# A change to a kernel

A Trainium2 kernel in Tile. Each change is traced through the code before it is run; then its result is given, and at the end why.

## The inputs

The reference program's inputs, by name, type and shape:

~~~text
x: float32 [6250, 128]
src: int32 [100000]
dst: int32 [100000]
edge_attr_64: float32 [100000, 64]
edge_weight1: float32 [100000, 1]
L0_gnn_W_w: float32 [128, 128]
L0_gnn_W_b: float32 [128]
L0_gnn_a_w: float32 [256, 1]
L0_gnn_a_b: float32 [1]
L1_gnn_u: float32 [64, 64]
L1_gnn_W1a: float32 [192, 128]
L1_gnn_b1a: float32 [128]
L1_gnn_W1b: float32 [128, 128]
L1_gnn_b1b: float32 [128]
L1_gnn_W2a: float32 [320, 128]
L1_gnn_b2a: float32 [128]
L1_gnn_W2b: float32 [128, 128]
L1_gnn_b2b: float32 [128]
L2_gnn_Wl1: float32 [128, 256]
L2_gnn_bl1: float32 [256]
L2_gnn_Wr1: float32 [128, 256]
L2_gnn_br1: float32 [256]
L2_gnn_We1: float32 [1, 256]
L2_gnn_att1: float32 [4, 64]
L2_gnn_cb1: float32 [256]
L2_gnn_bng1: float32 [256]
L2_gnn_bnb1: float32 [256]
L2_gnn_pa: float32 []
L2_gnn_Wl2: float32 [256, 128]
L2_gnn_bl2: float32 [128]
L2_gnn_Wr2: float32 [256, 128]
L2_gnn_br2: float32 [128]
L2_gnn_We2: float32 [1, 128]
L2_gnn_att2: float32 [1, 128]
L2_gnn_cb2: float32 [128]
L2_gnn_bng2: float32 [128]
L2_gnn_bnb2: float32 [128]
L2_gnn_skipW: float32 [128, 128]
L2_gnn_skipb: float32 [128]
L3_gnn_W1_in: float32 [256, 128]
L3_gnn_b1_in: float32 [128]
L3_gnn_W2_in: float32 [128, 128]
L3_gnn_b2_in: float32 [128]
L3_gnn_W1_hid: float32 [256, 128]
L3_gnn_b1_hid: float32 [128]
L3_gnn_W2_hid: float32 [128, 128]
L3_gnn_b2_hid: float32 [128]
L3_gnn_W1_out: float32 [256, 128]
L3_gnn_b1_out: float32 [128]
L3_gnn_W2_out: float32 [128, 128]
L3_gnn_b2_out: float32 [128]
~~~

## The kernel

This version passes the check below. Parts that the changes do not touch are left out, as marked.

~~~python
from contextlib import ExitStack
import concourse.bass as bass
import concourse.tile as tile
from concourse import mybir
from concourse._compat import with_exitstack
from concourse.masks import make_identity
F32 = mybir.dt.float32
BF = mybir.dt.bfloat16
I32 = mybir.dt.int32
AF = mybir.ActivationFunctionType
OP = mybir.AluOpType
AX = mybir.AxisListType
PSUM = bass.MemoryType.PSUM
DRAM = bass.MemoryType.DRAM
P = 128
N = 6250
NT = 49
NP = NT * P
# ... lines 19 to 24 stand in the diff
D = 128
HEADS = 4
# ... lines 27 to 39 stand in the diff
        return t
    def column(pool, src, n, name):
        t = pool.tile([n, 1], F32, name=name)
        nc.sync.dma_start(t, bass.AP(tensor=src.tensor, offset=src.offset, ap=[[1, n], [1, 1]]))
        return t
    def gather(dst, table, idx):
        nc.gpsimd.indirect_dma_start(
            out=dst, out_offset=None, in_=table,
            in_offset=bass.IndirectOffsetOnAxis(ap=idx, axis=0),
# ... lines 49 to 66 stand in the diff
    endS = const.tile([P, NT], I32, name="endS")
    endD = const.tile([P, NT], I32, name="endD")
    hasS = const.tile([P, NT], F32, name="hasS")
# ... lines 70 to 77 stand in the diff
            xs = x[:, 7 * g:7 * g + 7, :]
            mean = work.tile([P, 7], F32, name="mean")
            V.tensor_reduce(mean, xs, AX.X, OP.add)
            V.tensor_scalar(mean, mean, 1.0 / D, None, op0=OP.mult)
            xc = work.tile([P, 7, D], F32, name="xc")
            V.tensor_tensor(xc, xs, mean[:, :, None].to_broadcast([P, 7, D]), OP.subtract)
            sq = work.tile([P, 7, D], F32, name="sq")
            S.activation(sq, xc, AF.Square)
            var = work.tile([P, 7], F32, name="var")
            V.tensor_reduce(var, sq, AX.X, OP.add)
            V.tensor_scalar(var, var, 1.0 / D, LN_EPS, op0=OP.mult, op1=OP.add)
            S.activation(var, var, AF.Sqrt)
            V.reciprocal(var, var)
            V.scalar_tensor_tensor(h[:, 7 * g:7 * g + 7, :], xc, 0.0,
                                   var[:, :, None].to_broadcast([P, 7, D]),
                                   op0=OP.max, op1=OP.mult)
        return h
    def transposed(pool, psum, h, blocks=1):
        hT = pool.tile([P, blocks, NP], F32, name="hT")
        for b in range(blocks):
            for i0 in range(0, NT, 4):
                n = min(4, NT - i0)
                pt = psum.tile([P, 4, P], F32, name="pt")
                for j in range(n):
                    nc.tensor.transpose(pt[:, j, :], h[:, i0 + j, b * P:(b + 1) * P], ident)
                S.copy(hT[:, b, i0 * P:(i0 + n) * P], pt[:, :n, :].rearrange("f j n -> f (j n)"))
        return hT
    def project(work, psum, hT, w, bias, width, tables, blocks=1, keep=None):
        for i in range(NT):
            pp = psum.tile([P, 512], F32, name="pp")
            for b in range(blocks):
                nc.tensor.matmul(pp[:, :width], hT[:, b, i * P:(i + 1) * P], w[:, b, :],
                                 start=b == 0, stop=b == blocks - 1)
            if keep is None:
                ev = work.tile([P, width], F32, name="ev")
            else:
                ev = keep[:, i, :]
            V.tensor_tensor(ev, pp[:, :width], bias, OP.add)
            for t, c0, n in tables:
                nc.sync.dma_start(t[i * P:(i + 1) * P, :], ev[:, c0:c0 + n])
    def mask_tile(pool, src, s, name):
        t = pool.tile([P, SUP * 512], BF, name=name)
        nc.sync.dma_start(t, bass.AP(tensor=src.tensor, offset=src.offset + s * SUP * 512,
                                     ap=[[0, P], [1, SUP * 512]]))
        return t
    def rows_of(t, ch):
        return t.rearrange("(ch p c) f -> ch p (c f)", p=P, c=4)[ch]
    def store_rows(work, psum, sc, dst, ch):
        pb = psum.tile([P, 4, P], F32, name="pb")
        for c in range(4):
            nc.tensor.transpose(pb[:, c, :], slots(sc)[:, c, :], ident)
        row = work.tile([P, 4, P], F32, name="row")
        S.copy(row, pb)
        nc.sync.dma_start(rows_of(dst, ch), row.rearrange("p c f -> p (c f)"))
    with ExitStack() as st:
        srt = st.enter_context(tc.tile_pool(name="srt", bufs=1))
        T0 = dram.tile([NP, D], F32, name="T0")
        s_tab = srt.tile([P, NT], F32, name="s_tab")
        d_tab = srt.tile([P, NT], F32, name="d_tab")
        with ExitStack() as sn:
            big = sn.enter_context(tc.tile_pool(name="n0", bufs=1))
            work = sn.enter_context(tc.tile_pool(name="n0w", bufs=2))
            psum = sn.enter_context(tc.tile_pool(name="n0p", bufs=2, space=PSUM))
# ... lines 141 to 143 left out
            asrc = bcast_row(big, a["L0_gnn_a_w"][0:D, :], D, "asrc")
            adst = bcast_row(big, a["L0_gnn_a_w"][D:2 * D, :], D, "adst")
            h = ln_relu(big, work)
            hT = transposed(big, psum, h)
            project(work, psum, hT, w0, b0, D, [(T0, 0, D)], keep=h)
            for tab, row in ((s_tab, asrc), (d_tab, adst)):
                for g in range(NT // 7):
                    pr = work.tile([P, 7, D], F32, name="pr")
                    V.tensor_tensor(pr, h[:, 7 * g:7 * g + 7, :],
                                    row[:, None, :].to_broadcast([P, 7, D]), OP.mult)
                    V.tensor_reduce(tab[:, 7 * g:7 * g + 7], pr, AX.X, OP.add)
        src_i = srt.tile([P, TC], I32, name="src_i")
        dst_i = srt.tile([P, TC], I32, name="dst_i")
        wgt = srt.tile([P, TC], F32, name="wgt")
        nc.sync.dma_start(src_i, a["src"].rearrange("(p t) -> p t", t=TC))
        nc.sync.dma_start(dst_i, a["dst"].rearrange("(p t) -> p t", t=TC))
        nc.sync.dma_start(wgt, a["edge_weight1"].rearrange("(p t) o -> p (t o)", t=TC))
        tri_l = srt.tile([P, P], F32, name="tri_l")
        V.tensor_scalar(tri_l, iof, pid, None, op0=OP.is_lt)
        tri_u = srt.tile([P, P], F32, name="tri_u")
        V.tensor_scalar(tri_u, iof, pid, None, op0=OP.is_gt)
        recS = srt.tile([P, TC, 4], I32, name="recS")
        recD = srt.tile([P, TC, 4], I32, name="recD")
        posS = srt.tile([P, TC], I32, name="posS")
        posD = srt.tile([P, TC], I32, name="posD")
        posE = srt.tile([P, TC], I32, name="posE")
        e_s = srt.tile([P, TC], F32, name="e_s")
# ... lines 171 to 177 stand in the diff
                in_=src, in_offset=None,
            )
            tc.declare_no_dep(ins.ins, group=group, reason="each edge has a row of its own")
            tc.add_to_no_dep_group(group, ins.ins)
            members.append(ins)
        def after_all(ins, members):
            info = mybir.DependencyInfo(mybir.DependencyClass.Sync, mybir.DependencyReason.DATA)
            for m in members:
                tc.add_manual_dep(ins.ins, m.ins.name, info, reason="reads the scattered rows")
        def counting_sort(name, key_i, tab, e_out, pos, end, has, rcnt, each):
            with ExitStack() as ss:
                one = ss.enter_context(tc.tile_pool(name=f"so{name}", bufs=1))
                w = ss.enter_context(tc.tile_pool(name=f"sw{name}", bufs=3))
                hp = ss.enter_context(tc.tile_pool(name=f"sh{name}", bufs=8))
                ps = ss.enter_context(tc.tile_pool(name=f"sp{name}", bufs=1, space=PSUM))
                kf = one.tile([P, TC], F32, name="kf")
                lo = one.tile([P, TC], F32, name="lo")
                hi = one.tile([P, TC], F32, name="hi")
                ti = one.tile([P, TC], I32, name="ti")
                tj = one.tile([P, TC], I32, name="tj")
                V.tensor_copy(kf, key_i)
                V.tensor_scalar(ti, key_i, P - 1, None, op0=OP.bitwise_and)
                V.tensor_copy(lo, ti)
                V.tensor_scalar(tj, key_i, 7, None, op0=OP.logical_shift_right)
                V.tensor_copy(hi, tj)
                def onehots(t, n):
# ... lines 204 to 207 left out
                    oh = w.tile([P, n, NT], BF, name=f"oh{n}")
# ... lines 209 to 212 left out
                ph = ps.tile([P, NT], F32, name="ph")
                for g in range(TC // 8):
                    ol, oh = onehots(8 * g, 8)
# ... lines 216 to 231 left out
                last = one.tile([P, NT], F32, name="last")
# ... lines 233 to 241 left out
                for g in range(TC // 4):
                    t = 4 * g
                    ol, oh = onehots(t, 4)
# ... lines 245 to 252 left out
                    V.tensor_scalar(olt, lr, pid, None, op0=OP.is_equal)
                    same = w.tile([P, 4], F32, name="same")
                    for j in range(4):
                        scr = w.tile([P, P], BF, name="scr")
                        V.scalar_tensor_tensor(scr, kr[:, j, :], kf[:, t + j:t + j + 1], tri_l,
                                               op0=OP.is_equal, op1=OP.mult,
                                               accum_out=same[:, j:j + 1])
                    pd = ps.tile([P, 4, NT], F32, name="pd")
                    for j in range(4):
                        nc.tensor.matmul(pd[:, j, :], ol[:, j, :], oh[:, j, :], start=True,
                                         stop=True)
                    pe = ps.tile([P, 2, 4, NT], F32, name="pe")
# ... lines 265 to 267 left out
                        nc.tensor.matmul(pe[:, 0, j, :], olt[:, j, :], before, start=True,
                                         stop=True)
                        nxt = hp.tile([P, NT], F32, name="nxt")
                        V.tensor_tensor(nxt, before, pd[:, j, :], OP.add)
                        before = nxt
                    sel = w.tile([P, 2, 4, NT], F32, name="sel")
                    V.tensor_tensor(sel, pe, oh[:, None, :, :].to_broadcast([P, 2, 4, NT]), OP.mult)
                    got = w.tile([P, 2, 4], F32, name="got")
                    V.tensor_reduce(got, sel, AX.X, OP.add)
                    V.scalar_tensor_tensor(pos[:, t:t + 4], got[:, 0, :], 1.0, same, op0=OP.add,
                                           op1=OP.add)
# ... lines 279 to 288 stand in the diff
        cur = {}
        def move_dst(t):
            if t % 8 == 0:
                cur["ea"] = ea_pool.tile([P, 8, 64], F32, name="ea")
                nc.sync.dma_start(cur["ea"], ea_in[:, t:t + 8, :])
            V.tensor_scalar(posE[:, t:t + 4], posD[:, t:t + 4], -1.0, None, op0=OP.add)
# ... lines 295 to 301 stand in the diff
            ab = bcast_row(one, a["L0_gnn_a_b"], 1, "ab")
            e = one.tile([P, TC], F32, name="e")
            V.scalar_tensor_tensor(e, e_s, ab, e_d, op0=OP.add, op1=OP.add)
            V.scalar_tensor_tensor(e, e, 0.01, e, op0=OP.mult, op1=OP.max)
            pad = one.tile([P, TC], F32, name="pad")
            V.tensor_scalar(pad, src_i, float(N), -BIG, op0=OP.is_ge, op1=OP.mult)
            V.tensor_tensor(e, e, pad, OP.add)
            mx = one.tile([P, 1], F32, name="mx")
            V.tensor_reduce(mx, e, AX.X, OP.max)
            allmx = one.tile([P, 1], F32, name="allmx")
            nc.gpsimd.partition_all_reduce(allmx, mx, P, bass.bass_isa.ReduceOp.max)
            nmx = one.tile([P, 1], F32, name="nmx")
            V.tensor_scalar(nmx, allmx, -1.0, None, op0=OP.mult)
            sm = one.tile([P, 1], F32, name="sm")
            S.activation(e, e, AF.Exp, bias=nmx, scale=1.0, accum_out=sm)
            allsm = one.tile([P, 1], F32, name="allsm")
            nc.gpsimd.partition_all_reduce(allsm, sm, P, bass.bass_isa.ReduceOp.add)
            V.reciprocal(allsm, allsm)
            V.tensor_copy(recS[:, :, 0], src_i)
            V.tensor_copy(recS[:, :, 1], dst_i)
            V.tensor_scalar(recS[:, :, 2].bitcast(F32), e, allsm, None, op0=OP.mult)
            V.memset(recS[:, :, 3], 0)
        for t in range(TC):
            scatter(R4S, posS[:, t:t + 1], recS[:, t, :], "R4S", mem_s)
# ... lines 326 to 333 stand in the diff
                for k in range(2):
                    t = one.tile([P, TC, 4], I32, name=f"keys{k}")
                    ins = nc.sync.dma_start(
                        t.rearrange("p t w -> p (t w)"),
                        bass.AP(tensor=R.tensor, offset=R.offset + 4 * k,
                                ap=[[TC * 4, P], [1, TC * 4]]))
                    after_all(ins, mem)
                    halves.append(t)
                keep = one.tile([P, TC], BF, name="keep")
                V.tensor_tensor(keep, halves[0][:, :, 0], halves[1][:, :, 0], OP.is_equal)
                nc.sync.dma_start(keep_d.rearrange("(p t) -> p t", t=TC), keep)
                if neg_d is not None:
                    neg = one.tile([P, TC], BF, name="neg")
                    V.tensor_scalar(neg, keep, -1.0, BIG, op0=OP.add, op1=OP.mult)
                    nc.sync.dma_start(neg_d.rearrange("(p t) -> p t", t=TC), neg)
    def load_records(t, R, mem):
        ins = nc.sync.dma_start(
            t.rearrange("p (ch c) w -> p ch (c w)", c=4),
# ... lines 352 to 358 stand in the diff
        return resD[:, 4 * ch + c, 0:1]
    A0 = dram.tile([EP, D], F32, name="A0")
    with ExitStack() as st:
        one = st.enter_context(tc.tile_pool(name="l0", bufs=1))
        w = st.enter_context(tc.tile_pool(name="l0w", bufs=3))
        gp = st.enter_context(tc.tile_pool(name="l0g", bufs=6))
        ps = st.enter_context(tc.tile_pool(name="l0p", bufs=2, space=PSUM))
        resS = one.tile([P, CH * 4, 4], I32, name="resS")
        load_records(resS, R4S, mem_s)
        att = resS.bitcast(F32)
        prev = None
        for ch in range(CH):
            if ch % SUP == 0:
                mk = mask_tile(w, keepS_d, ch // SUP, "mk")
            g = gp.tile([P, 4, D], F32, name="g")
            for c in range(4):
                gather(g[:, c, :], T0, resS[:, 4 * ch + c, 1:2])
            V.tensor_tensor(g, g, att[:, 4 * ch:4 * ch + 4, 2:3].to_broadcast([P, 4, D]), OP.mult)
            pt = ps.tile([P, 4, P], F32, name="pt")
            for c in range(4):
                nc.tensor.transpose(pt[:, c, :], g[:, c, :], ident)
            z = w.tile([P, 512], F32, name="z")
            S.copy(slots(z), pt)
            sc = w.tile([P, 512], F32, name="sc")
            k0 = (ch % SUP) * 512
            V.tensor_tensor_scan(sc, mk[:, k0:k0 + 512], z,
                                 0.0 if prev is None else prev[:, 511:512], OP.mult, OP.add)
            prev = sc
            store_rows(w, ps, sc, A0, ch)
        for i in range(NT):
            g = gp.tile([P, D], F32, name="gn")
# ... lines 390 to 394 left out
    with ExitStack() as st:
        one = st.enter_context(tc.tile_pool(name="l1", bufs=1))
# ... lines 397 to 400 left out
        wb = one.tile([P, D], F32, name="wb")
# ... lines 402 to 413 left out
        with ExitStack() as sn:
            work = sn.enter_context(tc.tile_pool(name="l1n", bufs=2))
            psum = sn.enter_context(tc.tile_pool(name="l1q", bufs=2, space=PSUM))
            h = ln_relu(work, work)
            hT = transposed(one, psum, h)
            project(work, psum, hT, wa, b1a, D, [(T1, 0, D)])
        with ExitStack() as se:
            w = se.enter_context(tc.tile_pool(name="l1w", bufs=3))
            gp = se.enter_context(tc.tile_pool(name="l1g", bufs=6))
            ps = se.enter_context(tc.tile_pool(name="l1p", bufs=2, space=PSUM))
            prev = None
            for ch in range(CH):
                if ch % SUP == 0:
                    mk = mask_tile(w, keepD_d, ch // SUP, "mk")
# ... lines 428 to 438 left out
                pz = ps.tile([P, 4, P], F32, name="pz")
# ... lines 440 to 445 left out
                sc = w.tile([P, 512], F32, name="sc")
                k0 = (ch % SUP) * 512
                V.tensor_tensor_scan(sc, mk[:, k0:k0 + 512], z,
                                     0.0 if prev is None else prev[:, 511:512], OP.mult, OP.add)
                prev = sc
                store_rows(w, ps, sc, A1, ch)
        with ExitStack() as sn:
            w = sn.enter_context(tc.tile_pool(name="l1m", bufs=4))
            ps = sn.enter_context(tc.tile_pool(name="l1r", bufs=2, space=PSUM))
            pu = ps.tile([P, 512], F32, name="py")
            nc.tensor.matmul(pu[:, 0:1], w2u, u0, start=True, stop=True)
            cst = one.tile([P, 1], F32, name="cst")
            V.tensor_tensor(cst, pu[:, 0:1], b2a, OP.add)
            for i in range(NT):
# ... lines 460 to 473 left out
                pz = ps.tile([P, P], F32, name="pz")
# ... lines 475 to 479 left out
                py = ps.tile([P, 512], F32, name="py")
# ... lines 481 to 513 left out
    def attention_pass(name, TL, TR, we, att, heads, dst, width):
        blocks = 2 if heads > 1 else 1
        F = blocks * P
        with ExitStack() as se:
            one = se.enter_context(tc.tile_pool(name=f"{name}o", bufs=1))
            w = se.enter_context(tc.tile_pool(name=f"{name}w", bufs=2))
            gp = se.enter_context(tc.tile_pool(name=f"{name}g", bufs=3))
            ps = se.enter_context(tc.tile_pool(name=f"{name}p", bufs=2, space=PSUM))
# ... lines 522 to 524 left out
            if heads > 1:
# ... lines 526 to 529 left out
                for b in range(blocks):
                    col = column(one, att[2 * b:2 * b + 2, :], P, f"col{b}")
                    for k in range(2):
                        hd = 2 * b + k
                        rows = slice(64 * k, 64 * k + 64)
# ... lines 535 to 540 left out
            else:
                col = column(one, att, P, "col")
# ... lines 543 to 548 left out
            for ch in range(CH):
                if ch % SUP == 0:
                    mk = mask_tile(w, negD_d, ch // SUP, "mk")
                neg = mk[:, (ch % SUP) * 512:(ch % SUP) * 512 + 512]
# ... lines 553 to 566 left out
                    px = ps.tile([P, 4, P], F32, name="pt")
# ... lines 568 to 570 left out
                    pq = ps.tile([P, 4, P], F32, name="pt")
# ... lines 572 to 598 left out
                row = w.tile([P, 4, width], F32, name="row")
                for b in range(blocks):
                    if heads > 1:
                        rb = ps.tile([P, 512], F32, name="ps")
                        pb = ps.tile([P, 512], F32, name="ps")
                        nc.tensor.matmul(pb, sel[:, b, :], p, start=True, stop=True)
                        nc.tensor.matmul(rb, sel[:, b, :], r, start=True, stop=True)
                    else:
                        rb, pb = r, p
# ... lines 608 to 613 left out
                    pk = ps.tile([P, 4, P], F32, name="pb")
# ... lines 615 to 617 left out
                pk = ps.tile([P, 4, P], F32, name="pb")
# ... lines 619 to 644 left out
    with ExitStack() as sn:
        big = sn.enter_context(tc.tile_pool(name="l2n", bufs=1))
        work = sn.enter_context(tc.tile_pool(name="l2m", bufs=2))
        psum = sn.enter_context(tc.tile_pool(name="l2q", bufs=2, space=PSUM))
# ... lines 649 to 652 left out
        for k, nm in ((0, "L2_gnn_bl1"), (1, "L2_gnn_br1")):
# ... lines 654 to 660 left out
        hT = transposed(big, psum, h)
        project(work, psum, hT, wlr, blr, 2 * F1, [(TL1, 0, F1), (TR1, F1, F1)])
        for i in range(NT):
            pp = psum.tile([P, 512], F32, name="pp")
# ... lines 665 to 669 left out
    with ExitStack() as sn:
        big = sn.enter_context(tc.tile_pool(name="l3n", bufs=1))
        work = sn.enter_context(tc.tile_pool(name="l3m", bufs=2))
        psum = sn.enter_context(tc.tile_pool(name="l3q", bufs=2, space=PSUM))
# ... lines 674 to 676 left out
        pa = bcast_row(big, a["L2_gnn_pa"], 1, "pa")
# ... lines 678 to 681 left out
        for k, nm in ((0, "L2_gnn_bl2"), (1, "L2_gnn_br2")):
            nc.sync.dma_start(blr[:, k * D:(k + 1) * D],
                              bass.AP(tensor=a[nm].tensor, offset=a[nm].offset,
                                      ap=[[0, P], [1, D]]))
        y = big.tile([P, NT, F1], F32, name="y")
        attention_nodes(work, A2A, W2A, F1, HEADS, cb, y)
        batch_norm_prelu(work, psum, y, F1, bg, bb, pa)
        yT = transposed(big, psum, y, blocks=2)
        project(work, psum, yT, wlr, blr, 2 * D, [(TL2, 0, D), (TR2, D, D)], blocks=2)
    attention_pass("gb", TL2, TR2, a["L2_gnn_We2"], a["L2_gnn_att2"], 1, A2B, W2B)
    with ExitStack() as sn:
        big = sn.enter_context(tc.tile_pool(name="l4n", bufs=1))
        work = sn.enter_context(tc.tile_pool(name="l4m", bufs=2))
        psum = sn.enter_context(tc.tile_pool(name="l4q", bufs=2, space=PSUM))
        cb = bcast_row(big, a["L2_gnn_cb2"], D, "cb")
        bg = bcast_row(big, a["L2_gnn_bng2"], D, "bg")
        bb = bcast_row(big, a["L2_gnn_bnb2"], D, "bb")
        pa = bcast_row(big, a["L2_gnn_pa"], 1, "pa")
        y = big.tile([P, NT, D], F32, name="y")
        attention_nodes(work, A2B, W2B, D, 1, cb, y)
        batch_norm_prelu(work, psum, y, D, bg, bb, pa)
# ... lines 703 to 773 stand in the diff
    out = np.full((rows, *v.shape[1:]), fill, v.dtype)
    out[:len(v)] = v
    return out
def kernel(**inputs):
    import numpy as np
    import concourse.bacc as bacc
    from concourse.bass_utils import run_bass_kernel_spmd
    nc = bacc.Bacc("TRN2", target_bir_lowering=False, num_devices=1)
    arrays, args = {}, {}
    for name, v in inputs.items():
        v = np.asarray(v)
        if name == "x":
            v = _padded(v, NP, 0)
        elif name in _EDGES:
            v = _padded(v, EP, _EDGES[name])
# ... lines 789 to 793 left out
    with tile.TileContext(nc) as tc:
# ... lines 795 to 797 left out
~~~

## The check

Each version is built for the chip and then run in the instruction-level simulator with its race detector on. The run must end, and the outputs must be finite and agree with the reference within bounds. A version can fail by a data race, a semaphore race, a deadlock, NaN or inf, wrong values, a read of memory that it has not written, or a refusal by the build. The simulator fills memory that was never written with NaN and refuses most reads of bytes that still belong to an earlier tile. Tile gives a tile its slot at its first write; tiles of one tag take their slots in the order in which the code first writes them, while other ready work may be reordered; a deadlock over slots is found when the kernel is built. The race detector takes semaphore waits and drains, with what follows from them, as order. Queue order serves between TensorE's matmuls and transposes, except in the row-tile case below; on another engine it does not order a compute instruction's write after an earlier compute instruction's read, whatever the distance. It also counts as data races, when nothing orders them, two engines on one PSUM bank and 32-partition quadrant, reads included; two matmuls from different row tiles of one tiling mode into one bank and quadrant; and two Pool instructions in which different Q7 cores both read or both write the same 16 partitions, the cores being counted from each operand's start partition. A wait on an engine's compute instruction covers its earlier compute instructions. Most reads of SBUF or PSUM bytes last written under another tensor's name are refused, padding included.

## Change 1, to the kernel above

~~~diff
--- before.py
+++ after.py
@@ -19,6 +19,7 @@
 TAIL = N - (NT - 1) * P
 E = 100000
 TC = 784
+TR = 782
 EP = TC * P
 CH = EP // 512
 SUP = 4
@@ -27,13 +28,110 @@
 BIG = 3.0e38
 LN_EPS = 1e-5
 BN_EPS = 1e-5
+WIN = 128
+def window(k):
+    return min(max(32 * k - 64, 0), NP - WIN)
 @with_exitstack
 def tile_gnn_stack(ctx: ExitStack, tc: tile.TileContext, a: dict, out: bass.AP):
     nc = tc.nc
     V = nc.vector
+    const = ctx.enter_context(tc.tile_pool(name="shared", bufs=1))
+    ident = const.tile([P, P], F32, name="ident")
+    make_identity(nc, ident)
+    iof = const.tile([P, P], F32, name="iof")
+    nc.gpsimd.iota(iof, pattern=[[1, P]], base=0, channel_multiplier=0,
+                   allow_small_or_imprecise_dtypes=True)
+    pid = const.tile([P, 1], F32, name="pid")
+    nc.gpsimd.iota(pid, pattern=[[0, 1]], base=0, channel_multiplier=1,
+                   allow_small_or_imprecise_dtypes=True)
+    ones = const.tile([P, P], F32, name="ones")
+    V.memset(ones, 1.0)
+    ones_tail = const.tile([P, P], F32, name="ones_tail")
+    V.tensor_scalar(ones_tail, pid.to_broadcast([P, P]), float(TAIL), None, op0=OP.is_lt)
+    srcE = const.tile([P, TC], I32, name="srcE")
+    endE = const.tile([P, TC], F32, name="endE")
+    sh = dict(ident=ident, iof=iof, pid=pid, ones=ones, ones_tail=ones_tail, srcE=srcE, endE=endE)
+    dram = ctx.enter_context(tc.tile_pool(name="shared_d", bufs=1, space=DRAM))
+    for nm in ("dw_d", "neg_d", "keep_d"):
+        sh[nm] = dram.tile([256 + EP], BF, name=nm)
+    R = EP // 1024
+    flag = const.tile([P, 1], I32, name="flag")
+    with ExitStack() as st:
+        one = st.enter_context(tc.tile_pool(name="pre", bufs=1))
+        ps = st.enter_context(tc.tile_pool(name="prep", bufs=2, space=PSUM))
+        d_i = one.tile([R, 1024], I32, name="d_i")
+        nc.sync.dma_start(d_i, a["dst"].rearrange("(r j) -> r j", j=1024))
+        s_i = one.tile([R, 1024], I32, name="s_i")
+        nc.scalar.dma_start(s_i, a["src"].rearrange("(r j) -> r j", j=1024))
+        edge_i = one.tile([R, 2], I32, name="edge_i")
+        V.memset(edge_i[:, 0:1], -1)
+        V.memset(edge_i[:, 1:2], 1 << 20)
+        dcol = bass.AP(tensor=a["dst"].tensor, offset=a["dst"].offset + 1023,
+                       ap=[[1024, R - 1], [1, 1]])
+        nc.sync.dma_start(edge_i[1:R, 0:1], dcol)
+        dcol = bass.AP(tensor=a["dst"].tensor, offset=a["dst"].offset + 1024,
+                       ap=[[1024, R - 1], [1, 1]])
+        nc.sync.dma_start(edge_i[0:R - 1, 1:2], dcol)
+        dx = one.tile([R, 1026], F32, name="dx")
+        V.tensor_copy(dx[:, 1:1025], d_i)
+        V.tensor_copy(dx[:, 0:1], edge_i[:, 0:1])
+        V.tensor_copy(dx[:, 1025:1026], edge_i[:, 1:2])
+        wb = one.tile([R, 3], F32, name="wb")
+        nc.gpsimd.iota(wb, pattern=[[32, 3]], base=-64, channel_multiplier=64,
+                       allow_small_or_imprecise_dtypes=True)
+        V.tensor_scalar(wb, wb, 0.0, float(NP - WIN), op0=OP.max, op1=OP.min)
+        dw = one.tile([R, 1024], F32, name="dw")
+        for j, (lo, hi) in enumerate(((0, 256), (256, 768), (768, 1024))):
+            V.tensor_scalar(dw[:, lo:hi], dx[:, 1 + lo:1 + hi], wb[:, j:j + 1], None,
+                            op0=OP.subtract)
+        step = one.tile([R, 1025], F32, name="step")
+        V.tensor_tensor(step, dx[:, 1:1026], dx[:, 0:1025], OP.subtract)
+        ext = one.tile([R, 3], F32, name="ext")
+        V.tensor_reduce(ext[:, 0:1], step, AX.X, OP.min)
+        V.tensor_reduce(ext[:, 1:2], dw, AX.X, OP.min)
+        V.tensor_reduce(ext[:, 2:3], dw, AX.X, OP.max)
+        V.tensor_scalar(ext[:, 0:2], ext[:, 0:2], 0.0, None, op0=OP.is_lt)
+        V.tensor_scalar(ext[:, 2:3], ext[:, 2:3], float(WIN - 1), None, op0=OP.is_gt)
+        bad = one.tile([R, 1], F32, name="bad")
+        V.tensor_reduce(bad, ext, AX.X, OP.add)
+        pf = ps.tile([P, 1], F32, name="pf")
+        nc.tensor.matmul(pf, ones[:R, :], bad, start=True, stop=True)
+        V.tensor_copy(flag, pf)
+        keep = one.tile([R, 1024], BF, name="keep")
+        V.tensor_scalar(keep, step[:, 0:1024], 0.0, None, op0=OP.is_equal)
+        neg = one.tile([R, 1024], BF, name="neg")
+        V.tensor_scalar(neg, keep, -1.0, BIG, op0=OP.add, op1=OP.mult)
+        dwb = one.tile([R, 1024], BF, name="dwb")
+        V.tensor_copy(dwb, dw)
+        for src, nm in ((dwb, "dw_d"), (neg, "neg_d"), (keep, "keep_d")):
+            nc.sync.dma_start(sh[nm][256:256 + EP].rearrange("(r j) -> r j", j=1024), src)
+        last = one.tile([R, 1024], F32, name="last")
+        V.tensor_scalar(last, step[:, 1:1025], 0.0, None, op0=OP.is_gt)
+        V.scalar_tensor_tensor(last, dw, 1.0, last, op0=OP.add, op1=OP.mult)
+        V.tensor_scalar(last, last, -1.0, None, op0=OP.add)
+        sf = one.tile([R, 1024], F32, name="sf")
+        V.tensor_copy(sf, s_i)
+        for nat, col in ((last, endE), (sf, srcE)):
+            for h in range(2):
+                pt = ps.tile([P, 4, P], F32, name="pt")
+                for j in range(4):
+                    q = 4 * h + j
+                    nc.tensor.transpose(pt[:, j, :R], nat[:, q * P:(q + 1) * P], ident[:R, :R])
+                V.tensor_copy(col.rearrange("p (r j) -> p j r", j=8)[:, 4 * h:4 * h + 4, :],
+                              pt[:, :, :R])
+    far = nc.values_load(flag[0:1, 0:1], min_val=0, max_val=3 * R)
+    with tc.If(far == 0) as cond:
+        stack(tc, a, out, sh, True)
+    with cond.Else():
+        stack(tc, a, out, sh, False)
+@with_exitstack
+def stack(ctx: ExitStack, tc: tile.TileContext, a: dict, out: bass.AP, sh: dict, fast: bool):
+    nc = tc.nc
+    V = nc.vector
     S = nc.scalar
-    const = ctx.enter_context(tc.tile_pool(name="const", bufs=1))
-    dram = ctx.enter_context(tc.tile_pool(name="dram", bufs=1, space=DRAM))
+    tag = "f" if fast else "g"
+    const = ctx.enter_context(tc.tile_pool(name=f"{tag}const", bufs=1))
+    dram = ctx.enter_context(tc.tile_pool(name=f"{tag}dram", bufs=1, space=DRAM))
     def bcast_row(pool, src, n, name):
         t = pool.tile([P, n], F32, name=name)
         nc.sync.dma_start(t, bass.AP(tensor=src.tensor, offset=src.offset, ap=[[0, P], [1, n]]))
@@ -49,18 +147,8 @@
         )
     def slots(t):
         return t.rearrange("f (p c) -> f c p", c=4)
-    ident = const.tile([P, P], F32, name="ident")
-    make_identity(nc, ident)
-    iof = const.tile([P, P], F32, name="iof")
-    nc.gpsimd.iota(iof, pattern=[[1, P]], base=0, channel_multiplier=0,
-                   allow_small_or_imprecise_dtypes=True)
-    pid = const.tile([P, 1], F32, name="pid")
-    nc.gpsimd.iota(pid, pattern=[[0, 1]], base=0, channel_multiplier=1,
-                   allow_small_or_imprecise_dtypes=True)
-    ones = const.tile([P, P], F32, name="ones")
-    V.memset(ones, 1.0)
-    ones_tail = const.tile([P, P], F32, name="ones_tail")
-    V.tensor_scalar(ones_tail, pid.to_broadcast([P, P]), float(TAIL), None, op0=OP.is_lt)
+    ident, iof, pid = sh["ident"], sh["iof"], sh["pid"]
+    ones, ones_tail = sh["ones"], sh["ones_tail"]
     x = const.tile([P, NT, D], F32, name="x")
     nc.sync.dma_start(x, a["x"].rearrange("(i p) f -> p i f", p=P))
     resD = const.tile([P, CH * 4, 4], I32, name="resD")
@@ -70,8 +158,11 @@
     hasD = const.tile([P, NT], F32, name="hasD")
     rcntD = const.tile([P, NT], F32, name="rcntD")
     keepS_d = dram.tile([EP], BF, name="keepS_d")
-    keepD_d = dram.tile([EP], BF, name="keepD_d")
-    negD_d = dram.tile([EP], BF, name="negD_d")
+    if fast:
+        keepD_d, negD_d = sh["keep_d"][256:256 + EP], sh["neg_d"][256:256 + EP]
+    else:
+        keepD_d = dram.tile([EP], BF, name="keepD_d")
+        negD_d = dram.tile([EP], BF, name="negD_d")
     def ln_relu(pool, work):
         h = pool.tile([P, NT, D], F32, name="h")
         for g in range(NT // 7):
@@ -171,7 +262,7 @@
         e_d = srt.tile([P, TC], F32, name="e_d")
         R4S = dram.tile([EP + 1, 4], I32, name="R4S")
         R4D = dram.tile([EP + 1, 4], I32, name="R4D")
-        EAD = dram.tile([EP, 64], F32, name="EAD")
+        EAD = a["edge_attr_64"] if fast else dram.tile([EP, 64], F32, name="EAD")
         def scatter(dst, idx, src, group, members):
             ins = nc.gpsimd.indirect_dma_start(
                 out=dst, out_offset=bass.IndirectOffsetOnAxis(ap=idx, axis=0),
@@ -279,10 +370,11 @@
                     V.tensor_copy(e_out[:, t:t + 4], got[:, 1, :])
                     if each is not None:
                         each(t)
-        V.tensor_copy(recD[:, :, 0], dst_i)
-        V.tensor_copy(recD[:, :, 1], src_i)
-        V.tensor_copy(recD[:, :, 2].bitcast(F32), wgt)
-        V.memset(recD[:, :, 3], 0)
+        if not fast:
+            V.tensor_copy(recD[:, :, 0], dst_i)
+            V.tensor_copy(recD[:, :, 1], src_i)
+            V.tensor_copy(recD[:, :, 2].bitcast(F32), wgt)
+            V.memset(recD[:, :, 3], 0)
         ea_pool = st.enter_context(tc.tile_pool(name="ea", bufs=3))
         ea_in = a["edge_attr_64"].rearrange("(p t) f -> p t f", t=TC)
         mem_d, mem_e, mem_s = [], [], []
@@ -295,7 +387,8 @@
             for j in range(4):
                 scatter(R4D, posD[:, t + j:t + j + 1], recD[:, t + j, :], "R4D", mem_d)
                 scatter(EAD, posE[:, t + j:t + j + 1], cur["ea"][:, (t + j) % 8, :], "EAD", mem_e)
-        counting_sort("d", dst_i, d_tab, e_d, posD, endD, hasD, rcntD, move_dst)
+        counting_sort("d", dst_i, d_tab, e_d, posD, endD, hasD, rcntD,
+                      None if fast else move_dst)
         counting_sort("s", src_i, s_tab, e_s, posS, endS, hasS, None, None)
         with ExitStack() as sa:
             one = sa.enter_context(tc.tile_pool(name="att", bufs=1))
@@ -326,8 +419,10 @@
         neg1 = srt.tile([1, 4], I32, name="neg1")
         V.memset(neg1, -1)
         with tc.tile_pool(name="msk", bufs=1) as one:
-            for R, mem, keep_d, neg_d in ((R4D, mem_d, keepD_d, negD_d),
-                                          (R4S, mem_s, keepS_d, None)):
+            orders = [(R4S, mem_s, keepS_d, None)]
+            if not fast:
+                orders.insert(0, (R4D, mem_d, keepD_d, negD_d))
+            for R, mem, keep_d, neg_d in orders:
                 ins = nc.sync.dma_start(R[0:1, :], neg1)
                 mem.append(ins)
                 halves = []
@@ -352,7 +447,17 @@
             bass.AP(tensor=R.tensor, offset=R.offset + 4,
                     ap=[[16, P], [4 * 512, CH], [1, 16]]))
         after_all(ins, mem)
-    load_records(resD, R4D, mem_d)
+    if fast:
+        for w, nm in enumerate(("dst", "src", "edge_weight1")):
+            words = resD.bitcast(F32) if w == 2 else resD
+            v = a[nm] if w < 2 else a[nm].rearrange("e o -> (e o)")
+            with tc.tile_pool(name=f"fl{w}", bufs=1) as one:
+                t = one.tile([P, CH * 4], F32 if w == 2 else I32, name="t")
+                nc.sync.dma_start(t.rearrange("p (ch c) -> p ch c", c=4),
+                                  v.rearrange("(ch p c) -> p ch c", p=P, c=4))
+                V.tensor_copy(words[:, :, w], t)
+    else:
+        load_records(resD, R4D, mem_d)
     def src_of(ch, c):
         return resD[:, 4 * ch + c, 1:2]
     def dst_of(ch, c):
@@ -703,71 +808,223 @@
         for k in range(NT // 7):
             V.tensor_tensor(x[:, 7 * k:7 * k + 7, :], x[:, 7 * k:7 * k + 7, :],
                             y[:, 7 * k:7 * k + 7, :], OP.add)
-    feat = const.tile([P, NT, D], F32, name="feat")
-    for conv, nm in enumerate(("in", "hid", "out")):
-        TA = dram.tile([NP, D], F32, name=f"TA{conv}")
-        TB = dram.tile([NP, D], F32, name=f"TB{conv}")
-        A3 = dram.tile([EP, D], F32, name=f"A3{conv}")
-        with ExitStack() as st:
-            one = st.enter_context(tc.tile_pool(name=f"e{conv}", bufs=1))
-            top = one.tile([P, D], F32, name="top")
-            nc.sync.dma_start(top, a[f"L3_gnn_W1_{nm}"][0:D, :])
-            wab = one.tile([P, 1, 2 * D], F32, name="wab")
-            nc.sync.dma_start(wab[:, 0, D:], a[f"L3_gnn_W1_{nm}"][D:2 * D, :])
-            V.tensor_tensor(wab[:, 0, :D], top, wab[:, 0, D:], OP.subtract)
-            bab = one.tile([P, 2 * D], F32, name="bab")
-            V.memset(bab[:, D:], 0.0)
-            b1 = a[f"L3_gnn_b1_{nm}"]
-            nc.sync.dma_start(bab[:, :D], bass.AP(tensor=b1.tensor, offset=b1.offset,
-                                                  ap=[[0, P], [1, D]]))
-            wo = one.tile([P, D], F32, name="wo")
-            nc.sync.dma_start(wo, a[f"L3_gnn_W2_{nm}"])
-            bo = bcast_row(one, a[f"L3_gnn_b2_{nm}"], D, "bo")
-            with ExitStack() as sn:
-                work = sn.enter_context(tc.tile_pool(name=f"e{conv}n", bufs=2))
-                psum = sn.enter_context(tc.tile_pool(name=f"e{conv}q", bufs=2, space=PSUM))
-                h = ln_relu(work, work) if conv == 0 else feat
-                hT = transposed(work, psum, h)
-                project(work, psum, hT, wab, bab, 2 * D, [(TA, 0, D), (TB, D, D)])
-            w = st.enter_context(tc.tile_pool(name=f"e{conv}w", bufs=3))
-            gp = st.enter_context(tc.tile_pool(name=f"e{conv}g", bufs=4))
-            ps = st.enter_context(tc.tile_pool(name=f"e{conv}p", bufs=2, space=PSUM))
-            prev = None
-            for ch in range(CH):
-                if ch % SUP == 0:
-                    mk = mask_tile(w, negD_d, ch // SUP, "mk")
-                ga = gp.tile([P, 4, D], F32, name="ga")
-                gb = gp.tile([P, 4, D], F32, name="gb")
-                for c in range(4):
-                    gather(ga[:, c, :], TA, dst_of(ch, c))
-                    gather(gb[:, c, :], TB, src_of(ch, c))
-                V.tensor_tensor(ga, ga, gb, OP.add)
-                pt = ps.tile([P, 4, P], F32, name="pt")
-                for c in range(4):
-                    nc.tensor.transpose(pt[:, c, :], ga[:, c, :], ident)
-                z = w.tile([P, 512], F32, name="z")
-                S.activation(slots(z), pt, AF.Relu)
-                pz = ps.tile([P, 512], F32, name="pz")
-                nc.tensor.matmul(pz, wo, z, start=True, stop=True)
-                sc = w.tile([P, 512], F32, name="sc")
-                k0 = (ch % SUP) * 512
-                V.tensor_tensor_scan(sc, mk[:, k0:k0 + 512], pz,
-                                     0.0 if prev is None else prev[:, 511:512], OP.add, OP.max)
-                prev = sc
-                store_rows(w, ps, sc, A3, ch)
-            for i in range(NT):
-                g = gp.tile([P, D], F32, name="gn")
-                gather(g, A3, endD[:, i:i + 1])
-                V.tensor_tensor(g, g, bo, OP.add)
-                if conv < 2:
-                    V.tensor_scalar(feat[:, i, :], g, hasD[:, i:i + 1], 0.0, op0=OP.mult,
-                                    op1=OP.max)
-                else:
-                    V.scalar_tensor_tensor(x[:, i, :], g, hasD[:, i:i + 1], x[:, i, :],
-                                           op0=OP.mult, op1=OP.add)
+    def general_convs():
+        feat = const.tile([P, NT, D], F32, name="feat")
+        for conv, nm in enumerate(("in", "hid", "out")):
+            TA = dram.tile([NP, D], F32, name=f"TA{conv}")
+            TB = dram.tile([NP, D], F32, name=f"TB{conv}")
+            A3 = dram.tile([EP, D], F32, name=f"A3{conv}")
+            with ExitStack() as st:
+                one = st.enter_context(tc.tile_pool(name=f"e{conv}", bufs=1))
+                top = one.tile([P, D], F32, name="top")
+                nc.sync.dma_start(top, a[f"L3_gnn_W1_{nm}"][0:D, :])
+                wab = one.tile([P, 1, 2 * D], F32, name="wab")
+                nc.sync.dma_start(wab[:, 0, D:], a[f"L3_gnn_W1_{nm}"][D:2 * D, :])
+                V.tensor_tensor(wab[:, 0, :D], top, wab[:, 0, D:], OP.subtract)
+                bab = one.tile([P, 2 * D], F32, name="bab")
+                V.memset(bab[:, D:], 0.0)
+                b1 = a[f"L3_gnn_b1_{nm}"]
+                nc.sync.dma_start(bab[:, :D], bass.AP(tensor=b1.tensor, offset=b1.offset,
+                                                      ap=[[0, P], [1, D]]))
+                wo = one.tile([P, D], F32, name="wo")
+                nc.sync.dma_start(wo, a[f"L3_gnn_W2_{nm}"])
+                bo = bcast_row(one, a[f"L3_gnn_b2_{nm}"], D, "bo")
+                with ExitStack() as sn:
+                    work = sn.enter_context(tc.tile_pool(name=f"e{conv}n", bufs=2))
+                    psum = sn.enter_context(tc.tile_pool(name=f"e{conv}q", bufs=2, space=PSUM))
+                    h = ln_relu(work, work) if conv == 0 else feat
+                    hT = transposed(work, psum, h)
+                    project(work, psum, hT, wab, bab, 2 * D, [(TA, 0, D), (TB, D, D)])
+                w = st.enter_context(tc.tile_pool(name=f"e{conv}w", bufs=3))
+                gp = st.enter_context(tc.tile_pool(name=f"e{conv}g", bufs=4))
+                ps = st.enter_context(tc.tile_pool(name=f"e{conv}p", bufs=2, space=PSUM))
+                prev = None
+                for ch in range(CH):
+                    if ch % SUP == 0:
+                        mk = mask_tile(w, negD_d, ch // SUP, "mk")
+                    ga = gp.tile([P, 4, D], F32, name="ga")
+                    gb = gp.tile([P, 4, D], F32, name="gb")
+                    for c in range(4):
+                        gather(ga[:, c, :], TA, dst_of(ch, c))
+                        gather(gb[:, c, :], TB, src_of(ch, c))
+                    V.tensor_tensor(ga, ga, gb, OP.add)
+                    pt = ps.tile([P, 4, P], F32, name="pt")
+                    for c in range(4):
+                        nc.tensor.transpose(pt[:, c, :], ga[:, c, :], ident)
+                    z = w.tile([P, 512], F32, name="z")
+                    S.activation(slots(z), pt, AF.Relu)
+                    pz = ps.tile([P, 512], F32, name="pz")
+                    nc.tensor.matmul(pz, wo, z, start=True, stop=True)
+                    sc = w.tile([P, 512], F32, name="sc")
+                    k0 = (ch % SUP) * 512
+                    V.tensor_tensor_scan(sc, mk[:, k0:k0 + 512], pz,
+                                         0.0 if prev is None else prev[:, 511:512], OP.add, OP.max)
+                    prev = sc
+                    store_rows(w, ps, sc, A3, ch)
+                for i in range(NT):
+                    g = gp.tile([P, D], F32, name="gn")
+                    gather(g, A3, endD[:, i:i + 1])
+                    V.tensor_tensor(g, g, bo, OP.add)
+                    if conv < 2:
+                        V.tensor_scalar(feat[:, i, :], g, hasD[:, i:i + 1], 0.0, op0=OP.mult,
+                                        op1=OP.max)
+                    else:
+                        V.scalar_tensor_tensor(x[:, i, :], g, hasD[:, i:i + 1], x[:, i, :],
+                                               op0=OP.mult, op1=OP.add)
+    if fast:
+        edge_convs(tc, a, x, hasD, sh, ln_relu, transposed, project, bcast_row, column, gather)
+    else:
+        general_convs()
     nc.sync.dma_start(out[0:(NT - 1) * P, :].rearrange("(i p) f -> p i f", p=P),
                       x[:, 0:NT - 1, :])
     nc.sync.dma_start(out[(NT - 1) * P:N, :], x[0:TAIL, NT - 1, :])
+@with_exitstack
+def edge_convs(ctx, tc, a, x, hasD, sh, ln_relu, transposed, project, bcast_row, column, gather):
+    nc = tc.nc
+    V, S = nc.vector, nc.scalar
+    ident, iof, pid, srcE, endE = (sh[k] for k in ("ident", "iof", "pid", "srcE", "endE"))
+    cst = ctx.enter_context(tc.tile_pool(name="ec", bufs=1))
+    dram = ctx.enter_context(tc.tile_pool(name="ecd", bufs=1, space=DRAM))
+    names = ("in", "hid", "out")
+    TA = [dram.tile([NP, D], F32, name=f"TA{c}") for c in range(3)]
+    TB = [dram.tile([NP, D], F32, name=f"TB{c}") for c in range(3)]
+    hrow_d = dram.tile([NP], F32, name="hrow_d")
+    hrow = cst.tile([P, NP], BF, name="hrow")
+    with ExitStack() as st:
+        w = st.enter_context(tc.tile_pool(name="ech", bufs=1))
+        ps = st.enter_context(tc.tile_pool(name="echp", bufs=1, space=PSUM))
+        ph = ps.tile([NT, P], F32, name="ph")
+        nc.tensor.transpose(ph, hasD, ident)
+        hs = w.tile([NT, P], F32, name="hs")
+        V.tensor_copy(hs, ph)
+        nc.sync.dma_start(hrow_d.rearrange("(i p) -> i p", p=P), hs)
+        hb = bcast_row(w, hrow_d, NP, "hb")
+        V.tensor_copy(hrow, hb)
+    wab, bab, wo, bo = [], [], [], []
+    for c, nm in enumerate(names):
+        top = cst.tile([P, D], F32, name=f"top{c}")
+        nc.sync.dma_start(top, a[f"L3_gnn_W1_{nm}"][0:D, :])
+        t = cst.tile([P, 1, 2 * D], F32, name=f"wab{c}")
+        nc.sync.dma_start(t[:, 0, D:], a[f"L3_gnn_W1_{nm}"][D:2 * D, :])
+        V.tensor_tensor(t[:, 0, :D], top, t[:, 0, D:], OP.subtract)
+        wab.append(t)
+        t = cst.tile([P, 2 * D], F32, name=f"bab{c}")
+        V.memset(t[:, D:], 0.0)
+        b1 = a[f"L3_gnn_b1_{nm}"]
+        nc.sync.dma_start(t[:, :D], bass.AP(tensor=b1.tensor, offset=b1.offset,
+                                            ap=[[0, P], [1, D]]))
+        bab.append(t)
+        t = cst.tile([P, D], F32, name=f"wo{c}")
+        nc.sync.dma_start(t, a[f"L3_gnn_W2_{nm}"])
+        wo.append(t)
+        bo.append(column(cst, a[f"L3_gnn_b2_{nm}"], D, f"bo{c}"))
+    with ExitStack() as sn:
+        work = sn.enter_context(tc.tile_pool(name="ecn", bufs=2))
+        psum = sn.enter_context(tc.tile_pool(name="ecq", bufs=2, space=PSUM))
+        h = ln_relu(work, work)
+        hT = transposed(work, psum, h)
+        project(work, psum, hT, wab[0], bab[0], 2 * D, [(TA[0], 0, D), (TB[0], D, D)])
+    w = ctx.enter_context(tc.tile_pool(name="ecw", bufs=3))
+    gp = ctx.enter_context(tc.tile_pool(name="ecg", bufs=6))
+    ap = ctx.enter_context(tc.tile_pool(name="eca", bufs=2))
+    ps = ctx.enter_context(tc.tile_pool(name="ecp", bufs=2, space=PSUM))
+    p1 = ctx.enter_context(tc.tile_pool(name="ec1", bufs=1, space=PSUM))
+    for conv in range(3):
+        agg = ap.tile([P, NP], F32, name="agg")
+        nc.gpsimd.memset(agg, 0.0)
+        masks, live = {}, {}
+        carry = [None]
+        def rows(src, s, name):
+            t = gp.tile([P, SUP * 512], BF, name=name, bufs=3)
+            c0 = 256 if s == 0 else 0
+            nc.sync.dma_start(t[:, c0:], bass.AP(tensor=src.tensor,
+                                                 offset=src.offset + s * SUP * 512 + c0,
+                                                 ap=[[0, P], [1, SUP * 512 - c0]]))
+            return t
+        def spread(k):
+            if k % SUP == 0:
+                masks[k // SUP] = (rows(sh["dw_d"], k // SUP, "dwr"),
+                                   rows(sh["neg_d"], k // SUP, "ngr"))
+            c0 = 2 if k == 0 else 0
+            k0 = (k % SUP) * 512
+            gb = gp.tile([P, 4, D], F32, name="gb")
+            for c in range(c0, 4):
+                t = 4 * k - 2 + c
+                gather(gb[:, c, :], TB[conv], srcE[:, t:t + 1])
+            wr = gp.tile([P, D], F32, name="wr")
+            nc.sync.dma_start(wr, TA[conv][window(k):window(k) + WIN, :])
+            oh = w.tile([P, 512], F32, name="oh")
+            V.tensor_scalar(oh[:, c0 * P:], masks[k // SUP][0][:, k0 + c0 * P:k0 + 512], pid, None,
+                            op0=OP.is_equal)
+            pt = ps.tile([P, 512], F32, name="pt")
+            nc.tensor.matmul(pt[:, c0 * P:], wr, oh[:, c0 * P:], start=True, stop=False)
+            for c in range(c0, 4):
+                nc.tensor.matmul(pt[:, c * P:(c + 1) * P], gb[:, c, :], ident, start=False,
+                                 stop=c == 3)
+            z = w.tile([P, 512], F32, name="z")
+            S.activation(z[:, c0 * P:], pt[:, c0 * P:], AF.Relu)
+            live[k] = z
+        def scan(k):
+            c0 = 256 if k == 0 else 0
+            k0 = (k % SUP) * 512
+            z = live.pop(k)
+            pz = ps.tile([P, 512], F32, name="pz")
+            nc.tensor.matmul(pz[:, c0:], wo[conv], z[:, c0:], start=True, stop=True)
+            sc = w.tile([P, 512], F32, name="sc")
+            V.tensor_tensor_scan(sc[:, c0:], masks[k // SUP][1][:, k0 + c0:k0 + 512], pz[:, c0:],
+                                 0.0 if carry[0] is None else carry[0][:, 511:512],
+                                 OP.add, OP.max)
+            carry[0] = sc
+            live[k] = sc
+        def back(k):
+            c0 = 2 if k == 0 else 0
+            sc = live.pop(k)
+            pb = ps.tile([P, 4, P], F32, name="pb", bufs=1)
+            for c in range(c0, 4):
+                nc.tensor.transpose(pb[:, c, :], sc[:, c * P:(c + 1) * P], ident)
+            row = w.tile([P, 4, P], F32, name="row")
+            S.copy(row[:, c0:, :], pb[:, c0:, :])
+            en = w.tile([P, 4, P], F32, name="en")
+            for c in range(c0, 4):
+                t = 4 * k - 2 + c
+                V.tensor_scalar(en[:, c, :], iof, endE[:, t:t + 1], None, op0=OP.is_equal)
+            live[k] = (row, en)
+        def select(k):
+            c0 = 2 if k == 0 else 0
+            row, en = live.pop(k)
+            pa = p1.tile([P, P], F32, name="pa", bufs=2)
+            for c in range(c0, 4):
+                nc.tensor.matmul(pa, row[:, c, :], en[:, c, :], start=c == c0, stop=c == 3)
+            aw = agg[:, window(k):window(k) + WIN]
+            V.tensor_tensor(aw, aw, pa, OP.add)
+        def finish(i):
+            n = slice(i * P, (i + 1) * P)
+            f = w.tile([P, P], F32, name="f")
+            V.scalar_tensor_tensor(f, agg[:, n], bo[conv], hrow[:, n], op0=OP.add, op1=OP.mult)
+            pp = p1.tile([P, 2 * D], F32, name="pp")
+            if conv < 2:
+                S.activation(f, f, AF.Relu)
+                nc.tensor.matmul(pp, f, wab[conv + 1][:, 0, :], start=True, stop=True)
+                ev = w.tile([P, 2 * D], F32, name="ev")
+                V.tensor_tensor(ev, pp, bab[conv + 1], OP.add)
+                nc.scalar.dma_start(TA[conv + 1][n, :], ev[:, :D])
+                nc.scalar.dma_start(TB[conv + 1][n, :], ev[:, D:])
+            else:
+                nc.tensor.transpose(pp[:, :P], f, ident)
+                V.tensor_tensor(x[:, i, :], x[:, i, :], pp[:, :P], OP.add)
+        done = 0
+        for k in range(CH + 3):
+            if k < CH:
+                spread(k)
+            if 0 <= k - 1 < CH:
+                scan(k - 1)
+            if 0 <= k - 2 < CH:
+                back(k - 2)
+            if 0 <= k - 3:
+                select(k - 3)
+                while done < NT and (k - 3 == CH - 1 or (done + 1) * P <= window(k - 2)):
+                    finish(done)
+                    done += 1
 _EDGES = {"src": N, "dst": N, "edge_attr_64": 0, "edge_weight1": 0}
 def _padded(v, rows, fill):
     import numpy as np
~~~

### Trace

1. The hunks in order.
 - Constants: `TR`, `WIN`, `window(k)`.
 - New preamble: pool "shared" (`ident` to `endE`, `flag`), DRAM `dw_d`, `neg_d`, `keep_d` of 256+EP elements, pools "pre" and "prep", then `tc.If(far == 0)` with `stack` in each branch.
 - Inside `stack`: `keepD_d` and `negD_d` become slices at 256; `EAD` becomes the input; `recD`, `move_dst` and the R4D mask work run only when not fast; `resD` is filled from `dst`, `src` and the weights.
 - The old convolution loop moves into `general_convs`.
 - New `edge_convs`: pools ec, ecd, ech, echp, ecn, ecq, ecw, ecg, eca, ecp, ec1.

2. Sizes: EP = 784·128 = 100352, CH = 196, R = 98, so 98·1024 = EP and 98·8 = 784 columns. NP = 6272 and the largest window base is 6144.

3. Does `edge_i` have every cell written? The memsets fill both columns over 98 rows. The DMAs then write rows 1..97 of column 0 from dst[1024r-1] and rows 0..96 of column 1 from dst[1024(r+1)]. Row 0 keeps -1 and row 97 keeps 2^20. `dx` gets columns 1..1024, 0 and 1025, which is all 1026. `step` reads shifted slices of 1025. Complete.

4. Do the window bases match? `spread(k)` covers edges 512k-256 to 512k+255. In row r, offsets 0..255 belong to k=2r, 256..767 to 2r+1, and 768..1023 to 2r+2. Their bases 32k-64 are 64r-64, 64r-32 and 64r. The iota gives -64 + 64r + 32j, clamped to 0..6144. For r=0 all are 0. For r=97 they are 6144, 6144 and 6144 after clamping, and padding node 6250 becomes 106. They match `window(k)`.

5. Could unsuitable input reach the fast branch? `ext` holds the least step, the least dw and the greatest dw, each turned into 0 or 1. `bad` is at most 3 per row and the ones-matmul sums 98 partitions, so 294 = 3R bounds the load. Unsorted or far data selects the general branch. On the fast branch dw lies in 0..127, which bf16 holds exactly.

6. The preamble transposes take [98,128] with `ident[:R,:R]` into `pt[:, j, :R]`, and the copy reads only `:R`. Column 8r+q gets edges 1024r+128q+p, so column t is edges 128t+p. `endE` is (dw+1)·last-1, that is dw on a last edge and -1 elsewhere.

7. DRAM rows: only elements 256.. are written. `rows` with s=0 starts at 256; s=1 reads 2048..4095; s=48 ends at 100352, below 100608. The unread last 256 edges are 100096..100351, all padding since E=100000. `keepD_d` carries offset 256, and `mask_tile` adds `src.offset`, so it reads 256..100607, all written by the same named tiles.

8. Fast records: "(ch p c) -> p ch c" gives edge 512ch+4p+c, the layout `load_records` produced from R+4. Words 0, 1 and 2 are written through `resD`; word 3 is not. Printed readers use only 0 and 1. The attention readers are left out; no printed line takes word 3. `recD` and `R4D` have no printed fast reader, and `scatter` to them is inside `move_dst`, passed as None. `EAD` was filled at `posD-1`, the sorted edge index, which when dst is sorted is the input order up to the order of edges with one dst. The readers of it are left out, so a form requirement there cannot be checked. `endD` counts positions and stays valid.

9. First chunk, k=0: c0=2. Columns t = 0,1 come from 4k-2+c. `oh`, `pt`, `z`, `pz`, `sc`, `pb`, `row` and `en` are written and read from 256 or c=2 only. `carry` None gives initial 0.0; the mask is -3e38 at edge 0, so max picks `pz`. Nothing unwritten is read. At k=100, t = 398..401. At k=195, t = 778..781, below 784.

10. Does the PSUM accumulation in `pt` survive? The first matmul, `start=True`, writes columns c0·128..511 and sets their bits. The following `start=False` matmuls write 128-column parts of the same bank and add there. By the Trainium skill's PSUM page, a clear bit would overwrite, but these bits are set and no other `start=True` enters between. `pt` owns a whole bank. The result is TA[dst] + gb.T, the intended sum. `pa` likewise starts at c == c0.

11. Banks in the main loop: pt 2 + pz 2 + pb 1 + pa 2 + pp 1 = 8, exactly the limit. ecq and echp are closed before. The preamble has pf 2 and pt 2.

12. Space on the fast loop: cst about 21.8 KB (hrow 12544, weights 9216), ecw 11776·3=35328, ecg 12288+3072+24576=39936, agg 50176, x 25088, resD 12544, shared about 8.4 KB, small const tiles about 1 KB. That is about 194 KB in decimal thousands, against about 212,800 bytes. In ecn the two h and two hT use 100352, about 186 thousand in all. The general convolution phase is about 193 thousand with `srcE` and `endE` added.

13. Slot cycles? Iteration k issues spread(k), scan(k-1), back(k-2), select(k-3). z and sc live one trip with three slots; row and en likewise. scan(k) at k%4=3 runs after the next masks load; three mask slots cover both. `pb` has one slot and its S.copy follows in the same trip. `pp` is read before the next `finish` needs it. No reader is placed behind a later writer of its slot.

14. Could `finish(i)` run early? It demands (i+1)·128 <= window(k-2), the next window base. For i=0, 128 <= 32·6-64 gives next chunk 6, so later adds touch nodes >=128. At chunk 195 all remaining i up to 48 run. TA and TB of conv+1 thus have all 6272 rows before the next conv's first gather.

15. Numbers in `finish`: (agg+bo)·hrow, relu, then f.T @ wab gives [node,256]. The last conv transposes and adds to x. This equals the old (g+bo)·has. Nodes without edges have agg 0 and hrow 0. `hrow_d` order (i p) matches hasD transposed.

16. Engines: Pool does only iota, memset, SBUF gathers and the reduces; no PSUM operand. Vector has at most one PSUM tensor operand. Two-input Vector operations start at partition 0. DMAs touch no PSUM. Cross-engine waits come from the framework.

17. No printed fault remains. The riskiest access is the 256-element prefix with partial first tiles, closed by `c0 = 256 if s == 0 else 0` together with c0=2, or 256 in `scan`, in every stage. Residual doubt lies in whole-program branches reusing pool names such as "srt" and in the left-out readers of `EAD`. The forecast is a pass.

Verdict before the run: it passes the check (chance of passing: 75 in 100).

### Result

The version passed the check.

## Why change 1 passed

A near version produced NaN or inf:

~~~text
NonfiniteError: dw_d_75 has 32768 nan elements, 12.5%
~~~

From that version to this one:

~~~diff
--- before.py
+++ after.py
@@ -937,6 +937,8 @@
         def rows(src, s, name):
             t = gp.tile([P, SUP * 512], BF, name=name, bufs=3)
-            nc.sync.dma_start(t, bass.AP(tensor=src.tensor, offset=src.offset + s * SUP * 512,
-                                         ap=[[0, P], [1, SUP * 512]]))
+            c0 = 256 if s == 0 else 0
+            nc.sync.dma_start(t[:, c0:], bass.AP(tensor=src.tensor,
+                                                 offset=src.offset + s * SUP * 512 + c0,
+                                                 ap=[[0, P], [1, SUP * 512 - c0]]))
             return t
         def spread(k):
~~~

The riskiest place is the 256-element lead of the edge rows. The preamble writes `sh[nm][256:256 + EP]` only, so elements 0 to 255 of `dw_d` and `neg_d` are never written. In `rows`, `c0 = 256 if s == 0 else 0` makes the first of 49 loads start at element 256 and fill only `t[:, 256:]`. Every stage of chunk 0 also starts at 256 or at `c0 = 2`, so the unwritten head of the mask tile, and of `oh`, `pt`, `z`, `pz`, `sc` and `row`, is never read.

The near version loaded the whole `SUP * 512` = 2048 columns with `s` = 0. The broadcast `[0, P]` repeats the 256 unwritten elements on 128 partitions: 128·256 = 32768 of 128·2048 = 262144, which is 12.5%. Both numbers of the message match, and it names `dw_d_75`. The lines that differ touch only this load, so `spread` already skipped those columns and the load itself was stopped. The deciding rule, from the check's text and the message, is that memory never written holds NaN and a DMA that loads it as float data fails, even if no arithmetic uses the value.

`mask_tile` reads `keepD_d` and `negD_d` through slices whose offset is already 256.

On a chip. No chip run of this version is shown, and a pass in the simulator leaves that open.

The trace in hindsight. Steps 7 and 9 decided it: they pair the prefix left unwritten with `c0 = 256 if s == 0 else 0` and with the chunk-0 slices, and step 17 names that access as the riskiest.

Step 16 is false in "Pool does only iota, memset, SBUF gathers and the reduces": in the fast branch Pool also issues the 784 `scatter(R4S, ...)` DMAs.

Step 8 rests partly on left-out readers of `EAD` and of the attention records. Step 17 leaves open the reuse of pool names such as "srt" in both branches. The pass settles, for the simulator, that the build accepts the reused names and that the left-out readers accept the input tensor.

To carry over. When a DRAM buffer gets an unwritten lead so that chunks are shifted, check that the first load starts after the lead and that every stage of the first chunk reads only the columns it wrote.
